# A change to a kernel

A Trainium2 kernel in raw Bass. Each change is traced through the code before it is run; then its result is given, and at the end why.

## The inputs

The reference program's inputs, by name, type and shape:

~~~text
L0_attn_x: float32 [8, 512, 256]
L0_attn_qw: float32 [256, 256]
L0_attn_qb: float32 [256]
L0_attn_kw: float32 [256, 256]
L0_attn_vw: float32 [256, 256]
L0_attn_vb: float32 [256]
L0_attn_ow: float32 [256, 256]
L0_attn_ob: float32 [256]
L0_attn_lna_w: float32 [256]
L0_attn_lnb_w: float32 [256]
L0_attn_lnc_w: float32 [16]
L0_attn_lnd_w: float32 [16]
L0_attn_lqw: float32 [16, 16]
L0_attn_lqb: float32 [16]
L0_attn_lkw: float32 [16, 16]
L0_attn_lkb: float32 [16]
L0_attn_lvw: float32 [16, 16]
L0_attn_lvb: float32 [16]
L0_ffn_router_weight: float32 [32, 256]
L0_ffn_router_bias: float32 [32]
L0_ffn_gate_w: float32 [32, 128, 256]
L0_ffn_up_w: float32 [32, 128, 256]
L0_ffn_down_w: float32 [32, 256, 128]
L0_ffn_shared_gate_w: float32 [256, 256]
L0_ffn_shared_up_w: float32 [256, 256]
L0_ffn_shared_down_w: float32 [256, 256]
~~~

## The kernel

This version passes the check below. Parts that the changes do not touch are left out, as marked.

~~~python
import itertools
from contextlib import ExitStack
import numpy as np
import concourse.bass as bass
from concourse import mybir
F32 = mybir.dt.float32
BF16 = mybir.dt.bfloat16
I32 = mybir.dt.int32
U16 = mybir.dt.uint16
U32 = mybir.dt.uint32
ALU = mybir.AluOpType
ACT = mybir.ActivationFunctionType
AX = mybir.AxisListType
P = 128
BATCH, CTX, D = 8, 512, 256
HEADS, HD = 16, 16
ROWS = 16
TOKENS = BATCH * CTX
TT = TOKENS // P
REST = (CTX - ROWS) // ROWS
E, I, TOPK = 32, 128, 4
GROUPS, GSIZE, TOPG = 4, 8, 2
PAIRS = TOKENS * TOPK
# ... lines 24 to 28 left out
ROUTE_SCALE = 2.5
CAP = TOKENS + P
SPARE = E * CAP
CAP_TILES = CAP // P
USED_MOST = (PAIRS + E * (P - 1)) // P
# ... lines 34 to 41 stand in the diff
FIXED = 137
PART = 11
LATER = [(a, a + PART) for a in range(FIXED, USED_MOST, PART)]
assert LATER[-1][1] == USED_MOST
MOVES = 4
RING = MOVES * TOPK
NARROW = 26
def place_of(u):
    return u % (RING // 2) if u < RING + RING // 2 else u % RING
def before_in_place(u):
    return [v for v in range(max(u - RING, 0), u) if place_of(v) == place_of(u)][-1:]
# ... lines 53 to 56 left out
MOVED = [[n for n in range(TT - 1) if move_of(n) == m] for m in range(MOVES)]
ROW = D + 1
PITCH = D + 16
EARLY = 32
assert EARLY <= (PARTS[1][1] - 1) * TOPK - E * (P - 1) // P
# ... lines 62 to 70 stand in the diff
ADD_IN_LOOP = {3: 13, 6: 14, 7: 15}
ATT_STEPS = 4 + 6 * ITERATIONS - 1 + 2
LOGIT_STEPS = [4 + 6 * it + 2 for it in range(ITERATIONS)]
ROOTS = [1, 1, *GROUPS_OF_TILES[0:4]]
LAST_KEYS = 4 + 6 * (ITERATIONS - 1) + 3
SHARED = TT // 2
# ... lines 77 to 181 left out
def build_program(nc, x, qkvo, gate_up, down, sh_gate_up, sh_down, router, rows, cols, local, out,
                  tokens_dram, pairs_dram):
    ctx = ExitStack()
    with ctx:
        def sb(name, shape, dt=F32):
            return ctx.enter_context(nc.sbuf_tensor(name, shape, dt))
        def sem(name):
            return ctx.enter_context(nc.semaphore(name))
        two_banks = [ctx.enter_context(nc.psum_tensor(f"two_banks{i}", [P, 2, 512], F32)) for i in range(4)]
        bank = [two_banks[i // 2][:, i % 2, :] for i in range(8)]
# ... lines 192 to 195 left out
        x_sb = sb("x_sb", [P, TT, D])
# ... lines 197 to 207 left out
        prefix = [by_expert(sum(spans), k) for k in range(len(PARTS))]
# ... lines 209 to 221 left out
        wts = sb("wts", [P, TT, TOPK])
        slot_i = sb("slot_i", [P, TT * TOPK], I32)
        pause = sb("pause", [P, TT * TOPK], BF16)
        pair_ids = sb("pair_ids", [P, TT * TOPK], I32)
        used = sb("used", [1, 4], I32)
        tables = sb("tables", [1, 2, TABLE], I32)
        chunk = sb("chunk", [P, 3, E + 1])
        blank_at = sb("blank_at", [1, E], I32)
        first_slot = sb("first_slot", [P, E])
# ... lines 231 to 236 left out
        work = routing[:, 4 * TT * E:].rearrange("p (m n) -> p m n", m=3)
        def piece(k, n=1):
            return scratch[:, k * TT * E:(k + n) * TT * E]
        sc3 = piece(0).rearrange("p (t e) -> p t e", e=E)
        sel = piece(1)
        hot_0 = piece(2)[:, 0:E // 2].bitcast(BF16)
        tmp3 = work[:, 0, :].rearrange("p (t e) -> p t e", e=E)
        def att(k, n=1):
            return scratch[:, 2 * TT * E + TT * E // 2 + k * D:2 * TT * E + TT * E // 2 + (k + n) * D]
        work_flat = work[:, :, :].rearrange("p m n -> p (m n)")
        def att_w(k, n=1):
            return work_flat[:, k * D:(k + n) * D]
# ... lines 249 to 255 stand in the diff
        iota_g = sb("iota_g", [P, GROUPS])
        iota_u = sb("iota_u", [P, 2])
        ecol = sb("ecol", [P, 8])
        loopb = sb("loopb", [P, 26 * D])
        def lb(k, n=1):
            return loopb[:, k * D:(k + n) * D]
        xg = lb(0, 17)[:, 0:RING * PITCH].rearrange("p (r d) -> p r d", d=PITCH)
        more = work[:, 1:3, :].rearrange("p a n -> p (a n)")
        yb = [more[:, k * D:(k + 1) * D] for k in range(OUTS)]
# ... lines 265 to 270 stand in the diff
        xnT_0 = att(2).rearrange("p (c t) -> p c t", c=KC)
        pair_hid_0 = lb(18).rearrange("p (m t) -> p m t", m=2)
        xg_last = lb(19, 5)[:, 0:TOPK * PITCH].rearrange("p (r d) -> p r d", d=PITCH)
        pair_hid = lb(19, 4).rearrange("p (m t) -> p m t", m=2)
        table_out = sb("table_out", [P, 16])
# ... lines 276 to 280 left out
        batch_mask = sb("batch_mask", [P, 2, ROWS])
        spread = att_mem_b[:, 0:4 * P].rearrange("p (g a t) -> p g a t", g=4, a=4)
        local_sb = sb("local_sb", [P, 3, HD])
        blockw = lb(23, 3).rearrange("p (m h d) -> p m h d", m=6, d=HD)[:, 0:3]
        ones_f = lb(23, 3)[:, 4 * P:5 * P]
        at_a, at_b, at_c = att(0), att(1), att(2)
        staged_w = sb("staged_w", [P, 2, KC, 2 * I])
        at_d = staged_w[:, 0, 0, :]
        inT = att(3, 2).rearrange("p (m c t) -> p m c t", m=2, c=KC)
        at_T = att(5).rearrange("p (c t) -> p c t", c=KC)
        late_work = att(5)[:, 0:3 * E].rearrange("p (m n) -> p m n", m=3)
# ... lines 292 to 299 left out
        stop_i = sb("stop_i", [P, 1], I32)
# ... lines 301 to 334 left out
        moved = [sem(f"moved{r}") for r in range(RING)]
# ... lines 336 to 339 left out
        xg_in = [sem(f"xg_in{r}") for r in range(RING)]
        scattered = [sem(f"scattered{k}") for k in range(OUTS)]
# ... lines 342 to 345 left out
        hid_ready = sem("hid_ready")
# ... lines 347 to 349 left out
        gate_done = sem("gate_done")
        up_done = sem("up_done")
        pair_silu_done = sem("pair_silu_done")
        pair_hid_ready = sem("pair_hid_ready")
        pair_y_done = sem("pair_y_done")
# ... lines 355 to 360 stand in the diff
        stored = sem("stored")
        turn_ps = [bank[0][:, 0:D].rearrange("p (c t) -> p c t", c=KC),
                   bank[1][:, 0:D].rearrange("p (c t) -> p c t", c=KC)]
        diff_ps = bank[1][:, D:D + 1]
        early_turn_ps = [bank[0 if n % 2 == 0 and n < LATE_TURNS else 7][:, 0:D].rearrange("p (c t) -> p c t", c=KC)
                         for n in range(TT)]
        logit_ps = [bank[4], bank[5]]
        late_logit_ps = bank[7][:, D:2 * D]
        rank_ps = [bank[1][:, 0:8 * E], bank[1][:, 8 * E:16 * E], bank[1][:, 0:15 * E], bank[5][:, D:D + E]]
# ... lines 370 to 375 stand in the diff
        gate_ps, up_ps = bank[2], bank[3]
        pair_y_ps = bank[6].rearrange("p (i d) -> p i d", i=2)
        logit_0_ps = bank[7][:, D:D + E]
        gate_0_ps, up_0_ps = bank[4][:, 0:D], bank[4][:, D:2 * D]
        pair_y_0_ps = bank[5][:, 0:D]
        def y_ps(u):
            return bank[6 + u % 2][:, 0:D]
        x_rest = x[:, ROWS:CTX, :].rearrange("b (q j) d -> q b (j d)", j=REST)
        out_rest = out[:, ROWS:CTX, :].rearrange("b (q j) d -> q b (j d)", j=REST)
        pair_tiles = pairs_dram.rearrange("(p t k) d -> p t (k d)", t=TT, k=TOPK)
# ... lines 386 to 388 left out
        def _(sp):
            sp.dma_start(x_sb[:, 0, :], x[:, 0:ROWS, :]).then_inc(att_x_in, 16)
            sp.dma_start(row_sb[:, 0:FIRST_ROWS], rows[:, 0:FIRST_ROWS].to_broadcast([P, FIRST_ROWS])).then_inc(ob_in, 16)
            for g, (a, b) in enumerate(GROUPS_OF_TILES):
                sp.dma_start(x_sb[:, a:b, :].rearrange("p j d -> p (j d)"),
# ... lines 394 to 396 left out
                elif g == 2:
                    sp.dma_start(row_sb[:, FIRST_ROWS:], rows[:, FIRST_ROWS:].to_broadcast([P, ROW_LEN - FIRST_ROWS])
                                 ).then_inc(small_in, 16)
                elif g == 3:
# ... lines 401 to 409 left out
            sp.wait_ge(slots_ready, len(PARTS))
# ... lines 411 to 414 left out
            sp.wait_ge(pair_added, 10)
# ... lines 416 to 418 left out
            sp.wait_ge(up_done, SHARED - 2)
            sp.wait_ge(pair_added, KEPT_IN_XNT)
            sp.dma_start(gu_w[:, 26:E - 2], gate_up[:, 26:E - 2]).then_inc(gu_in[1], 16)
            sp.wait_ge(up_done, SHARED)
# ... lines 423 to 427 left out
            def make_blank(e):
                if e == 0:
                    sp.wait_ge(blanks_known, 1)
                first = e // EIDS * EIDS
                if first not in blanks_at:
                    _, blanks_at[first] = nc.values_load_multi_w_load_instructions(
                        blank_at[0:1, first:first + EIDS], engines=(mybir.EngineType.SP,), min_val=0, max_val=SPARE - P,
                        skip_runtime_bounds_check_because="a slot of an expert that is followed by P or more rows of its own")
                sp.dma_start(slots_dram[bass.ds(blanks_at[first][e % EIDS], P), :], blank[:, :]).then_inc(blanked, 16)
            rows_at = {}
            def load_row(u):
                first = u // EIDS * EIDS
                if first not in rows_at:
                    _, rows_at[first] = nc.values_load_multi_w_load_instructions(
                        tables[0:1, 1, first:first + EIDS], engines=(mybir.EngineType.SP,), min_val=0,
                        max_val=SPARE, skip_runtime_bounds_check_because="clamped to the spare rows where the table is made")
                return rows_at[first][u % EIDS]
            def load_tile(u):
                r = place_of(u)
                for v in before_in_place(u):
                    sp.wait_ge(x_turned, v + 1)
                    sp.wait_ge(scattered[v % OUTS], 16 * (v // OUTS + 1))
# ... lines 450 to 455 stand in the diff
                for k in range(TOPK):
                    sp.wait_ge(moved[move_of(n) * TOPK + k], 16 * (MOVED[move_of(n)].index(n) + 1))
            for u in range(FIXED):
# ... lines 459 to 470 stand in the diff
                    load_tile(u)
            slots = sp.value_load(used[0:1, 0:1], min_val=0, max_val=USED_MOST)
            used_parts(sp, slots, part)
# ... lines 474 to 497 stand in the diff
            made = [0]
            def const(ins):
                made[0] += 1
                ins.then_inc(consts_made, 1)
# ... lines 502 to 514 left out
            const(pool.memset(ones_b[:, :], 1.0))
            for mask, n, width in ((head_mask, HEADS // 2, HD), (quad_mask, 4, 32)):
                const(pool.memset(mask[:, :], 1.0))
                const(pool.affine_select(mask[:, :], mask[:, :], [[-width, n]], ALU.is_ge, 0.0, base=0,
                                         channel_multiplier=1))
                const(pool.affine_select(mask[:, :], mask[:, :], [[width, n]], ALU.is_ge, 0.0, base=width - 1,
# ... lines 521 to 523 left out
            pool.iota(blank[:, D:ROW].bitcast(I32), [[0, 1]], base=PAIRS, channel_multiplier=0).then_inc(blank_made, 1)
# ... lines 525 to 527 left out
            for g in range(4):
                q = batch_mask[32 * g:32 * g + 32]
                const(pool.affine_select(q[:, 0, :], q[:, 0, :], [[0, ROWS]], ALU.is_ge, MASKED, base=ROWS - 1,
                                         channel_multiplier=-1))
                const(pool.affine_select(q[:, 1, :], q[:, 1, :], [[0, ROWS]], ALU.is_ge, MASKED, base=-ROWS,
# ... lines 533 to 551 left out
            def move(n):
                t = (n + 1) % TT
                if t == 0:
                    pool.wait_ge(slots_ready, len(PARTS) + 1)
                else:
                    pool.wait_ge(slots_ready, 1 + [a <= t < b for a, b in PARTS].index(True))
                pool.wait_ge(staged, 2 * n + 2)
                if n >= NARROW:
                    for k in range(TOPK):
                        pool.wait_ge(moved[move_of(n - MOVES) * TOPK + k], 16 * (MOVED[move_of(n - MOVES)].index(n - MOVES) + 1))
# ... lines 562 to 569 left out
            def scatter(u):
                pool.wait_ge(y_ready, u + 1)
                pool.indirect_dma_start(out=pairs_dram,
# ... lines 573 to 575 left out
                                        oob_is_err=False).then_inc(scattered[u % OUTS], 16)
# ... lines 577 to 584 left out
            def part(a, b):
                for u in range(a, b):
                    scatter(u)
                for k in range(OUTS):
                    pool.wait_ge(scattered[k], 16 * len(range(k, b, OUTS)))
# ... lines 590 to 592 left out
        def _(act):
# ... lines 594 to 619 left out
            def stage(n):
# ... lines 621 to 625 left out
                if n < TT - 1:
                    for k in range(TOPK):
                        wait_if(act, moved[r + k], 16 * MOVED[move_of(n)].index(n))
                else:
                    act.wait_ge(pair_y_done, SHARED)
                act.activation(rows_of[:, :, 0:D], x_sb[:, t, :].unsqueeze(1).to_broadcast([P, TOPK, D]),
                               ACT.Identity, bias=shift[:, t:t + 1], scale=rstd[:, t:t + 1]).then_inc(staged, 1)
                act.activation(rows_of[:, :, D:ROW].rearrange("p r a -> p (r a)").bitcast(I32),
                               pair_ids[:, t * TOPK:(t + 1) * TOPK], ACT.Copy).then_inc(staged, 1)
            def work(step):
                for kind, j in fill(FILL_ACT, step):
# ... lines 637 to 647 left out
                    elif kind == "C":
# ... lines 649 to 652 left out
                        else:
                            act.wait_ge(logits_done, b - 1 if j < len(PARTS) else TT)
# ... lines 655 to 669 left out
                    elif kind == "E":
                        load_table(ACT.Exp)
                        act.wait_ge(att_exp, 2 * j + 1)
                        act.activation(prob, prob, ACT.Exp, scale=float(HD) ** -0.5).then_inc(att_exp, 1)
# ... lines 674 to 692 left out
            def gate(u):
                act.wait_ge(gu_done, u + 1)
                wait_if(act, hid_ready, u - 1)
                act.activation(silu[:, u % 2, 0:I], bank[2 + u % 2][:, 0:I], ACT.Silu).then_inc(silu_done, 1)
            def keep_y(u):
                act.wait_ge(y_done, u + 1)
                wait_if(act, scattered[u % OUTS], 16 * (u // OUTS))
                act.activation(yb[u % OUTS], y_ps(u), ACT.Copy).then_inc(y_ready, 1)
            def part(a, b):
                keep_x(a)
                keep_x(a + 1)
                for u in range(a, b):
# ... lines 705 to 711 left out
                    if u == SHARE_STEP:
                        act.wait_ge(gate_done, SHARED + 1)
# ... lines 714 to 721 left out
        def _(pe):
            pe.wait_ge(consts_made, 4)
            turned = [0]
            def turn(n):
# ... lines 726 to 730 left out
                elif n >= 2:
# ... lines 732 to 736 left out
            def logits(n, o):
                pe.wait_ge(xnT_ready, n + 1)
                for c in range(KC):
                    ins = pe.matmul(o, xnT[:, n, c, :] if n < TT - 1 else xnT_0[:, c, :], rt_w[:, c, :], start=(c == 0), stop=(c == KC - 1),
                                    skip_group_check=True)
                ins.then_inc(logits_done, 1)
            def logits_of_tile(n):
# ... lines 744 to 752 left out
                part, at = [(k, n + 1 - a) for k, (a, b) in enumerate(PARTS) if a <= n + 1 < b][0]
                logits(n, logit_ps[part][:, at * E:(at + 1) * E])
            def rank(part):
                pe.wait_ge(hot_ready, part + 1)
                if part < len(PARTS):
                    a, b = PARTS[part]
                    pe.matmul(rank_ps[part], ones_b[:, :], prefix[part][:, :, 0:b - a].rearrange("p e t -> p t e"), start=True,
                              stop=False, skip_group_check=True)
                    ins = pe.matmul(rank_ps[part], lower[:, :], hot[part][:, :, 1:].rearrange("p e t -> p t e"), start=False,
                                    stop=True, skip_group_check=True)
# ... lines 763 to 768 stand in the diff
                ins.then_inc(rank_done, 1)
            def gate_or_up(i, weights, o):
                q, m = divmod(i, 2)
                n = wide(i)
                for c in range(KC):
# ... lines 774 to 776 left out
            def gate_up_of_first():
                pe.wait_ge(xnT_ready, TT)
                for part, o, done in ((0, gate_0_ps, gate_done), (I, up_0_ps, up_done)):
                    for m in range(2):
                        for c in range(KC):
                            ins = pe.matmul(o[:, m * P:(m + 1) * P], sgu_w[:, m, c, part:part + I], xnT_0[:, c, :],
                                            start=(c == 0), stop=(c == KC - 1))
                    ins.then_inc(done, 1)
            def down_of_first():
                pe.wait_ge(pair_hid_ready, SHARED + 1)
# ... lines 787 to 789 left out
            def work(step):
                for kind, j in fill(FILL_PE, step):
                    if kind == "T":
                        turn(j)
                    elif kind == "L":
# ... lines 795 to 797 left out
                    elif kind == "X":
# ... lines 799 to 801 left out
                    elif kind == "Y":
                        turn_table(1)
                    elif kind == "G":
# ... lines 805 to 823 left out
            def turn_table(nth):
                pe.wait_ge(ecol_ready, nth)
# ... lines 826 to 918 left out
            def gate_up_of(u):
                pe.wait_ge(xT_ready, u + 1)
                pe.wait_ge(weights_staged, u + 1)
                if u == 0:
                    pe.wait_ge(pair_silu_done, SHARED)
                elif u == 1:
                    pe.wait_ge(pair_hid_ready, SHARED)
                wait_if(pe, hid_ready, u - 1)
# ... lines 927 to 931 left out
            def down_of(u, eid):
                pe.wait_ge(hid_ready, u + 1)
                if u == 0:
                    pe.wait_ge(dn_in[0], 64)
                    pe.wait_ge(dn_in[1], 16)
                    pe.wait_ge(pair_kept, SHARED)
# ... lines 938 to 942 left out
            def part(a, end):
# ... lines 944 to 978 left out
        def _(dve):
            done = [0]
            def seq(ins):
                done[0] += 1
                ins.then_inc(dve_seq, 1)
                dve.wait_ge(dve_seq, done[0])
# ... lines 985 to 991 left out
            def shifts(a, b):
                root()
                dve.scalar_tensor_tensor(shift[:, a:b], mv[:, a:b, 0:1].rearrange("p t a -> p (t a)"), -1.0,
                                         rstd[:, a:b], ALU.mult, ALU.mult).then_inc(norm_ready, 1)
# ... lines 996 to 1019 left out
            def chosen(a, b, nth, work):
                n = b - a
                TG = n * GROUPS
                dve.wait_ge(scores_done, nth)
# ... lines 1024 to 1054 left out
                for d, c in enumerate(wins, 1):
                    seq(dve.tensor_tensor(beats[:, :, 0:GROUPS - d], beats[:, :, 0:GROUPS - d], c, ALU.add))
                    seq(dve.tensor_tensor(beats[:, :, d:GROUPS], beats[:, :, d:GROUPS], c, ALU.subtract))
                yield
                seq(dve.tensor_scalar(small[:, 5, 0:TG], small[:, 1, 0:TG], float(GROUPS - TOPG), None, ALU.is_ge))
                seq(dve.tensor_tensor(s8, s8, small[:, 5, 0:TG].unsqueeze(2).to_broadcast([P, TG, GSIZE]), ALU.mult))
# ... lines 1061 to 1064 left out
                seq(dve.memset(top8[:, a:b, TOPK:], HUGE))
                masked = work[:, 0, 0:n * E].rearrange("p (t e) -> p t e", e=E)
# ... lines 1067 to 1072 left out
                else:
                    k = nth - 1
                    if k:
                        dve.tensor_copy(hot[k][:, :, 0], prefix[k - 1][:, :, spans[k - 1] // E - 1])
                    seq(dve.tensor_scalar(hot[k][:, :, 1:], masked.rearrange("p t e -> p e t"), -HUGE, None, ALU.is_equal))
                    dve.tensor_tensor_scan(prefix[k].rearrange("p e t -> p (e t)"), resets[k].rearrange("p e t -> p (e t)"),
                                           hot[k].rearrange("p e t -> p (e t)"), 0.0, ALU.mult, ALU.add
                                           ).then_inc(hot_ready, 1)
                yield
            def slots_of(a, b, nth, counts, start, chosen_of):
                n = b - a
                placed_ab = placed3[:, a:b]
                dve.wait_ge(rank_done, nth)
                seq(dve.tensor_tensor(placed_ab, counts.rearrange("p (t e) -> p t e", e=E),
                                      start[:, :].unsqueeze(1).to_broadcast([P, n, E]), ALU.add))
                seq(dve.tensor_tensor(placed_ab, chosen_of, placed_ab, ALU.mult))
                yield
                for t in range(a, b):
                    ins = dve.max(top8[:, t, :], placed3[:, t, :])
                seq(ins)
# ... lines 1093 to 1099 stand in the diff
                                                                                   hot[k][:, :, 1:].rearrange("p e t -> p t e")))
                      for k in range(len(PARTS))]
            pieces.append(itertools.chain(chosen(0, 1, len(PARTS) + 1, late_work),
                                          slots_of(0, 1, len(PARTS) + 1, rank_ps[-1], next_slot,
                                                   hot_0[:, :].unsqueeze(1))))
# ... lines 1105 to 1110 stand in the diff
            before, taken = chunk[:, 0, :], chunk[:, 1, :]
            def passed_by_early():
                passed, steps = e_row[:, 5, :], e_row[:, 6, :]
                seq(dve.tensor_tensor(passed, ends, iota_u[:, 0:1].to_broadcast([P, E]), ALU.is_le))
                seq(dve.tensor_tensor(steps, passed, step, ALU.mult))
                dve.tensor_reduce(ecol[:, 4:5], passed, AX.X, ALU.add)
# ... lines 1117 to 1122 stand in the diff
            def early_table():
                seq(dve.tensor_tensor_scan(ends, chunk[:, 2, 0:E], counts, 0.0, ALU.add, ALU.add))
                seq(dve.tensor_scalar(step, counts, -1.0, float(CAP_TILES), ALU.mult, ALU.add))
                seq(dve.tensor_scalar(before[:, 1:], ends, float(EARLY), None, ALU.min))
                seq(dve.tensor_tensor(taken[:, 0:E], before[:, 1:], before[:, 0:E], ALU.subtract))
                passed_by_early()
                seq(dve.tensor_tensor(ecol[:, 1:2], ecol[:, 6:7], iota_u[:, 0:1], ALU.add))
                dve.tensor_scalar(ecol[:, 1:2], ecol[:, 1:2], float(SPARE // P), None, ALU.min).then_inc(ecol_ready, 1)
            def keep_early_table():
                dve.wait_ge(table_turned, 1)
# ... lines 1133 to 1175 stand in the diff
                seq(dve.scalar_tensor_tensor(ecol[:, 2:4], ecol[:, 6:8], taken[:, 0:1], iota_u[:, :], ALU.add, ALU.add))
                dve.tensor_scalar(ecol[:, 2:4], ecol[:, 2:4], -float(EARLY), float(SPARE // P), ALU.add, ALU.min
                                  ).then_inc(ecol_ready, 1)
            def keep_late_table():
                dve.wait_ge(table_turned, 2)
                late = TABLE - P
                dve.tensor_copy(tables[0:1, 0, EARLY:P], table_ps[:, 0, EARLY:])
                dve.tensor_copy(tables[0:1, 0, P:], table_ps[:, 1, 0:late])
                dve.tensor_scalar(tables[0:1, 1, EARLY:P], table_ps[:, 2, EARLY:], float(P), None, ALU.mult)
                dve.tensor_scalar(tables[0:1, 1, P:], table_ps[:, 3, 0:late], float(P), None, ALU.mult
# ... lines 1186 to 1190 left out
            def statistic(k):
# ... lines 1192 to 1194 left out
                elif k in (1, 4):
# ... lines 1196 to 1198 left out
                elif k == 2:
                    shifts(a, b)
                elif k == 6:
                    shifts(*GROUPS_OF_TILES[2])
                else:
                    seq(dve.tensor_scalar(var_e[:, a:b], mv[:, a:b, 1:2].rearrange("p t a -> p (t a)"), EPS, None, ALU.add))
                    newton(rstd[:, a:b], var_e[:, a:b], half_root[:, 0:b - a])
                    dve.scalar_tensor_tensor(shift[:, a:b], mv[:, a:b, 0:1].rearrange("p t a -> p (t a)"), -1.0,
                                             rstd[:, a:b], ALU.mult, ALU.mult).then_inc(norm_ready, 1)
# ... lines 1208 to 1223 left out
            def add_pair(j):
                dve.wait_ge(pair_kept, j + 1)
                dve.wait_ge(staged, 2 * min(2 * j + 2, TT - 1))
                if j < SHARED - 1:
                    x_of = x_sb[:, 2 * j + 1:2 * j + 3, :].rearrange("p t d -> p (t d)")
                    dve.tensor_tensor(x_of, x_of, pair_kept_in[j], ALU.add).then_inc(pair_added, 1)
                else:
                    dve.tensor_tensor(x_sb[:, TT - 1, :], x_sb[:, TT - 1, :], pair_kept_in[j], ALU.add).then_inc(pair_added, 1)
            def work(step):
# ... lines 1233 to 1346 left out
            for it in range(ITERATIONS):
# ... lines 1348 to 1362 left out
                dve.tensor_tensor(prob3, prob3, per_row(hst[:, 0, :]), ALU.subtract).then_inc(att_exp, 1)
# ... lines 1364 to 1380 left out
            to_pe(dve.copy_predicated(att_out[:, 2, :], stop_i[:, 0:1].to_broadcast([P, D]), att_out[:, 1, :]))
# ... lines 1382 to 1390 left out
            dve.scalar_tensor_tensor(shift[:, 0:1], mv[:, 0, 0:1], -1.0, rstd[:, 0:1], ALU.mult, ALU.mult
                                     ).then_inc(norm_ready, 1)
            work(ATT_STEPS)
            sum4 = small[:, 6, 0:TT]
            def weights(part):
                h, part = divmod(part, 3 * TOPK + 2)
                a, b = HALVES[h]
                k, op = divmod(part, 3)
                if k < TOPK and op == 0:
                    seq(dve.tensor_tensor(tmp3[:, a:b], placed3[:, a:b], top8[:, a:b, k:k + 1].to_broadcast([P, b - a, E]),
                                          ALU.is_equal))
                elif k < TOPK and op == 1:
                    seq(dve.tensor_tensor(tmp3[:, a:b], tmp3[:, a:b], sc3[:, a:b], ALU.mult))
                elif k < TOPK:
                    seq(dve.tensor_reduce(wts[:, a:b, k:k + 1], tmp3[:, a:b], AX.X, ALU.add))
                elif op == 0:
                    seq(dve.tensor_reduce(sum4[:, a:b], wts[:, a:b, :], AX.X, ALU.add))
                    seq(dve.tensor_scalar(sum4[:, a:b], sum4[:, a:b], 1e-20, None, ALU.add))
                else:
                    seq(dve.reciprocal(sum4[:, a:b], sum4[:, a:b]))
                    seq(dve.tensor_scalar(sum4[:, a:b], sum4[:, a:b], ROUTE_SCALE, None, ALU.mult))
                    seq(dve.tensor_tensor(wts[:, a:b, :], wts[:, a:b, :],
                                          sum4[:, a:b].unsqueeze(2).to_broadcast([P, b - a, TOPK]), ALU.mult))
            def hidden(u):
                dve.wait_ge(silu_done, u + 1)
# ... lines 1416 to 1421 stand in the diff
                    first = u // EIDS * EIDS
                    if first not in ids:
                        if first == 0:
                            dve.wait_ge(tables_ready, 1)
                        elif first == EARLY:
# ... lines 1427 to 1442 left out
                for u in range(a, end):
# ... lines 1444 to 1455 left out
                    if u == SHARE_STEP + 1:
                        dve.wait_ge(pair_silu_done, SHARED + 1)
                        dve.wait_ge(up_done, SHARED + 1)
                        dve.tensor_tensor(pair_hid_0.rearrange("p m t -> p (m t)"), pair_hid_0.rearrange("p m t -> p (m t)"),
                                          up_0_ps, ALU.mult).then_inc(pair_hid_ready, 1)
                    elif u == ADD_FIRST:
                        dve.wait_ge(pair_y_done, SHARED + 1)
                        dve.wait_ge(staged, 2 * TT)
# ... lines 1464 to 1485 stand in the diff
    a = {n.replace("L0_attn_", "").replace("L0_ffn_", ""): np.asarray(v) for n, v in inputs.items()}
    def chunked(w):
        w = w.reshape(*w.shape[:-2], -1, P, w.shape[-1])
        return np.ascontiguousarray(np.moveaxis(w, -2, 0))
    gate_up = np.concatenate([a["gate_w"], a["up_w"]], axis=1).transpose(0, 2, 1)
# ... lines 1491 to 1511 left out
    pairs_dram = nc.dram_tensor("pairs_dram", (PAIRS, D), F32).ap()
# ... lines 1513 to 1515 left out
~~~

## The check

Each version is built for the chip and then run in the instruction-level simulator with its race detector on. The run must end, and the outputs must be finite and agree with the reference within bounds. A version can fail by a data race, a semaphore race, a deadlock, NaN or inf, wrong values, a read of memory that it has not written, or a refusal by the build. The simulator fills memory that was never written with NaN and refuses most reads of bytes that still belong to an earlier tile.

## Change 1, to the kernel above

~~~diff
--- before.py
+++ after.py
@@ -34,8 +34,8 @@
 GROUPS_OF_TILES = [(1, 5), (5, 9), (9, 17), (17, 25), (25, 32)]
 PARTS = [(1, 9), (9, 17), (17, 32)]
 HALVES = [(0, 16), (16, 32)]
-OUT_GROUPS = [(0, 1), (1, 9), (9, 17), (17, 25), (25, 28), (28, 30), (30, 32)]
-LOADS = 8
+OUT_GROUPS = [(1, 9), (9, 17), (17, 19), (0, 1), (19, 25), (25, 28), (28, 30), (30, 32)]
+LOADS = TT - 18
 N_CONSTS = 32
 MAGIC = float(0x5f3759df)
 HUGE = 3e38
@@ -62,9 +62,14 @@
 OUTS = 8
 EIDS = 4
 TABLE = 160
-FULL_LEAST = -(-(PAIRS - E * (P - 1)) // P)
-BLANK_FROM, BLANK_EVERY = 34, 2
-assert EARLY < BLANK_FROM and BLANK_FROM + BLANK_EVERY * (E - 1) < FULL_LEAST
+BLANKS_AT = [5 + e * (EARLY - 6) // (E - 1) for e in range(E)]
+STAGES = [16, 24, TT]
+DONE_BY = [(TOPK * P * t + E * (P - 1)) // P for t in STAGES[:-1]]
+IN_LOOP = 18
+SUM_FROM = 100
+SUM_ORDER = [*range(1, IN_LOOP + 1), 0, *range(IN_LOOP + 1, TT)]
+EARLY_LOADS = 5
+assert STAGES[0] == PARTS[1][1] - 1 and DONE_BY[-1] < FIXED and SUM_FROM + IN_LOOP * TOPK // 2 <= FIXED
 SOON = {29: 1, 30: 3, 31: 9}
 RANK_STEP = 2
 STAGE_IN_LOOP = {0: 29, 2: 30, 3: 31}
@@ -249,7 +254,7 @@
         load4 = gu_w[:, 0:2 * LOADS].rearrange("p (s e) c i -> p s (e c i)", s=LOADS
                                                ).rearrange("p s (k d) -> p s k d", k=TOPK)
         small = sb("small", [P, 7, TT * GROUPS // 2])
-        e_row = sb("e_row", [P, 9, E])
+        e_row = sb("e_row", [P, 10, E])
         top8 = sb("top8", [P, TT, 8])
         lower = sb("lower", [P, P], BF16)
         ones_b = sb("ones_b", [P, P], BF16)
@@ -265,6 +270,8 @@
         silu = att(0).rearrange("p (r n) -> p r n", r=2)
         hid = att(1).rearrange("p (r n) -> p r n", r=2)
         xT = att(3, 2).rearrange("p (r c t) -> p r c t", r=2, c=KC)
+        early4 = [flat.rearrange("p (k d) -> p k d", k=TOPK) for flat in (piece(0), sel, work[:, 0, :], lb(17, 4), lb(21, 4))]
+        assert len(early4) == EARLY_LOADS
         pair_silu = lb(17, 2)
         pair_kept_in = [xnT[:, 2 * j:2 * j + 2].rearrange("p n c t -> p (n c t)") for j in range(KEPT_IN_XNT)] + [
             att_w(0, 2), att_w(2, 2), lb(24, 2), lb(17)]
@@ -355,6 +362,7 @@
         pair_kept = sem("pair_kept")
         pair_added = sem("pair_added")
         parts_scattered = sem("parts_scattered")
+        early_in = [sem(f"early_in{s}") for s in range(EARLY_LOADS)]
         pairs_in = [sem(f"pairs_in{s}") for s in range(LOADS)]
         added = sem("added")
         tile_summed = sem("tile_summed")
@@ -370,6 +378,7 @@
         total_ps = bank[1][:, 15 * E:16 * E]
         last_total_ps = bank[5][:, D + E:D + 2 * E]
         early_total_ps = bank[1][:, 0:E]
+        mid_total_ps = bank[7][:, D + E:D + 2 * E]
         table_ps = bank[1][0:1, :].rearrange("p (k n) -> p k n", k=4)
         att_ps = [bank[4], bank[5], bank[0], bank[5]]
         qkv_ps = [bank[5][:, 0:D], bank[5][:, D:2 * D], bank[4][:, 0:D]]
@@ -450,6 +459,24 @@
                 if not before_in_place(u):
                     sp.wait_ge(moved[r], 16 * len(MOVED[r // TOPK]))
                 sp.dma_start(xg[:, r, 0:ROW], slots_dram[bass.ds(load_row(u), P), 0:ROW]).then_inc(xg_in[r], 16)
+            def store(a, b):
+                if a == 0:
+                    sp.dma_start(out[:, 0:ROWS, :], x_sb[:, 0, :]).then_inc(stored, 16)
+                else:
+                    sp.dma_start(out_rest[:, :, (a - 1) * D:(b - 1) * D],
+                                 x_sb[:, a:b, :].rearrange("p j d -> p (j d)")).then_inc(stored, 16)
+            def load_rows(q):
+                if q == 0:
+                    sp.wait_ge(hid_ready, SUM_FROM - EARLY)
+                    sp.wait_ge(pair_added, SHARED + 1)
+                if q < IN_LOOP:
+                    if q >= EARLY_LOADS:
+                        sp.wait_ge(tile_summed, q - EARLY_LOADS + 1)
+                    sp.dma_start(early4[q % EARLY_LOADS].rearrange("p k d -> p (k d)"), pair_tiles[:, SUM_ORDER[q], :]
+                                 ).then_inc(early_in[q % EARLY_LOADS], 16)
+                else:
+                    sp.dma_start(load4[:, q - IN_LOOP].rearrange("p k d -> p (k d)"), pair_tiles[:, SUM_ORDER[q], :]
+                                 ).then_inc(pairs_in[q - IN_LOOP], 16)
             sp.wait_ge(tables_ready, 1)
             last = PARTS[1][1] - 2
             for n in range(last - MOVES + 1, last + 1):
@@ -459,12 +486,24 @@
                 if u == EARLY:
                     sp.wait_ge(moved_last, 16 * TOPK)
                     sp.wait_ge(tables_ready, 2)
-                if u == FULL_LEAST:
                     sp.wait_ge(blanked, 16 * E)
                 load_tile(u)
-                e, rest = divmod(u - BLANK_FROM, BLANK_EVERY)
-                if 0 <= e < E and rest == 0:
-                    make_blank(e)
+                for e in range(E):
+                    if BLANKS_AT[e] == u:
+                        make_blank(e)
+                q, rest = divmod(u - DONE_BY[0] - RING + 1, 2)
+                if q >= 0 and rest == 0:
+                    load_rows(q)
+            loaded = (FIXED - DONE_BY[0] - RING) // 2 + 1
+            for q in range(loaded, STAGES[0]):
+                load_rows(q)
+            store(*OUT_GROUPS[0])
+            for k in range(OUTS):
+                sp.wait_ge(scattered[k], 16 * len(range(k, DONE_BY[1], OUTS)))
+            for q in range(STAGES[0], IN_LOOP):
+                load_rows(q)
+            sp.wait_ge(tile_summed, OUT_GROUPS[1][1] - 1)
+            store(*OUT_GROUPS[1])
             def part(a, b):
                 rows_at.clear()
                 for u in range(a, b):
@@ -474,24 +513,11 @@
             sp.wait_ge(parts_scattered, 1)
             for k in range(OUTS):
                 sp.wait_ge(scattered[k], 16 * len(range(k, FIXED, OUTS)))
-            def store(a, b):
-                if a == 0:
-                    sp.dma_start(out[:, 0:ROWS, :], x_sb[:, 0, :]).then_inc(stored, 16)
-                else:
-                    sp.dma_start(out_rest[:, :, (a - 1) * D:(b - 1) * D],
-                                 x_sb[:, a:b, :].rearrange("p j d -> p (j d)")).then_inc(stored, 16)
-            for n in range(TT):
-                if n >= LOADS:
-                    sp.wait_ge(tile_summed, n - LOADS + 1)
-                sp.dma_start(load4[:, n % LOADS].rearrange("p k d -> p (k d)"), pair_tiles[:, n, :]
-                             ).then_inc(pairs_in[n % LOADS], 16)
-                for a, b in OUT_GROUPS:
-                    if b == n - LOADS + 1:
-                        store(a, b)
-            for a, b in OUT_GROUPS:
-                if b > TT - LOADS:
-                    sp.wait_ge(tile_summed, b)
-                    store(a, b)
+            for q in range(IN_LOOP, TT):
+                load_rows(q)
+            for a, b in OUT_GROUPS[2:]:
+                sp.wait_ge(tile_summed, SUM_ORDER.index(b - 1) + 1)
+                store(a, b)
             sp.wait_ge(stored, 16 * len(OUT_GROUPS))
         @block.gpsimd
         def _(pool):
@@ -763,6 +789,9 @@
                     if part:
                         ins = pe.matmul(early_total_ps if part == 1 else total_ps, ones_b[:, :], prefix[part][:, :, b - a],
                                         start=True, stop=True, skip_group_check=True)
+                    if part == len(PARTS) - 1:
+                        ins = pe.matmul(mid_total_ps, ones_b[:, :], prefix[part][:, :, STAGES[1] + 1 - a], start=True,
+                                        stop=True, skip_group_check=True)
                 else:
                     pe.matmul(rank_ps[part], lower[:, :], hot_0[:, :], start=True, stop=True, skip_group_check=True)
                     ins = pe.matmul(last_total_ps, ones_b[:, :], hot_0[:, :], start=True, stop=True, skip_group_check=True)
@@ -1093,7 +1122,6 @@
                 dve.tensor_scalar(slot_i[:, a * TOPK:b * TOPK].rearrange("p (t k) -> p t k", k=TOPK), top8[:, a:b, 0:TOPK],
                                   -1.0, None, ALU.add).then_inc(slots_ready, 1)
                 yield
-            passed2 = e_row[:, 5:9, :].rearrange("p k e -> p (k e)")
             placed = sel
             placed3 = placed.rearrange("p (t e) -> p t e", e=E)
             pieces = [itertools.chain(chosen(*PARTS[k], k + 1, early_work), slots_of(*PARTS[k], k + 1, rank_ps[k], first_slot,
@@ -1105,6 +1133,7 @@
             def next_of(part):
                 next(pieces[part])
             def know_next():
+                dve.tensor_copy(e_row[:, 8, :], mid_total_ps)
                 seq(dve.tensor_tensor(next_slot[:, :], total_ps, first_slot[:, :], ALU.add))
             total, number, counts, ends, step = (e_row[:, k, :] for k in range(5))
             number = number.bitcast(I32)
@@ -1117,6 +1146,7 @@
                 seq(dve.tensor_reduce(ecol[:, 6:7], steps, AX.X, ALU.add))
                 seq(dve.tensor_scalar(ecol[:, 0:1], ecol[:, 4:5], float(E - 1), None, ALU.min))
             def early_counts():
+                dve.tensor_copy(e_row[:, 7, :], early_total_ps)
                 seq(dve.tensor_copy(number, early_total_ps))
                 seq(dve.tensor_scalar(number, number, 7, None, ALU.logical_shift_right))
                 seq(dve.tensor_copy(counts, number))
@@ -1133,43 +1163,46 @@
                 dve.tensor_copy(tables[0:1, 0, 0:EARLY], table_ps[:, 0, 0:EARLY])
                 dve.tensor_scalar(tables[0:1, 1, 0:EARLY], table_ps[:, 1, 0:EARLY], float(P), None, ALU.mult
                                   ).then_inc(tables_ready, 1)
-            late_ends, late_step = small[:, 4, :], small[:, 5, :]
-            late_n, late_from = passed2[:, 0:2 * E], passed2[:, 2 * E:4 * E]
-            late_passed = small[:, 0:2, :]
-            late_steps = small[:, 2:4, :]
+            spare = small[:, :, :].rearrange("p a n -> p (a n)")
+            late_work_2 = att(5)
+            L = len(STAGES) * E
+            counted = e_row[:, 7:10, :].rearrange("p a e -> p (a e)")
+            edges, late_steps = late_work_2[:, 0:L + E], spare[:, 0:2 * L].rearrange("p (c j) -> p c j", j=L)
+            late_ends, late_step = e_row[:, 1:4, :].rearrange("p a e -> p (a e)"), e_row[:, 4:7, :].rearrange("p a e -> p (a e)")
+            late_number, late_n = spare[:, 2 * L:3 * L].bitcast(I32), spare[:, 3 * L:4 * L]
+            late_passed = spare[:, 2 * L:4 * L].rearrange("p (c j) -> p c j", j=L)
             def late_table():
                 seq(dve.tensor_tensor(total, last_total_ps, next_slot[:, :], ALU.add))
                 dve.tensor_scalar(blank_at[0:1, :], total[0:1, :], -1.0, None, ALU.add).then_inc(blanks_known, 1)
                 yield
-                whole, all_of = late_n[:, 0:E], late_n[:, E:]
-                for over, dst in ((0, whole), (P - 1, all_of)):
-                    seq(dve.scalar_tensor_tensor(number, total, float(over), first_slot[:, :], ALU.add, ALU.subtract))
-                    seq(dve.tensor_scalar(number, number, 7, None, ALU.logical_shift_right))
-                    seq(dve.tensor_copy(dst, number))
+                seq(dve.tensor_tensor(counted[:, 2 * E:], total, first_slot[:, :], ALU.subtract))
+                seq(dve.tensor_scalar(late_number, counted, float(P - 1), None, ALU.add))
+                seq(dve.tensor_scalar(late_number, late_number, 7, None, ALU.logical_shift_right))
+                dve.tensor_copy(edges[:, 0:E], taken[:, 0:E])
+                seq(dve.tensor_copy(edges[:, E:], late_number))
                 yield
-                dve.tensor_copy(late_from[:, 0:E - 1], taken[:, 1:E])
-                dve.tensor_scalar(late_from[:, E - 1:E], whole[:, 0:1], -float(E * CAP_TILES), None, ALU.add)
-                dve.tensor_copy(late_from[:, E:2 * E - 1], whole[:, 1:])
-                dve.memset(late_from[:, 2 * E - 1:], 0.0)
-                dve.tensor_tensor(late_step[:, 0:E], whole, taken[:, 0:E], ALU.subtract)
-                seq(dve.tensor_tensor(late_step[:, E:], all_of, whole, ALU.subtract))
-                for h in range(2):
-                    ins = dve.tensor_tensor_scan(late_ends[:, h * E:(h + 1) * E], chunk[:, 2, 0:E],
-                                                 late_step[:, h * E:(h + 1) * E], 0.0, ALU.add, ALU.add)
+                seq(dve.tensor_tensor(late_n, edges[:, E:], edges[:, 0:L], ALU.subtract))
+                for a in range(0, L, E):
+                    ins = dve.tensor_tensor_scan(late_ends[:, a:a + E], chunk[:, 2, 0:E], late_n[:, a:a + E], 0.0, ALU.add, ALU.add)
                 seq(ins)
-                seq(dve.tensor_scalar(late_ends[:, E:], late_ends[:, E:], late_ends[:, E - 1:E], None, ALU.add))
+                for a in range(E, L, E):
+                    seq(dve.tensor_scalar(late_ends[:, a:a + E], late_ends[:, a:a + E], late_ends[:, a - 1:a], None, ALU.add))
                 yield
-                seq(dve.tensor_scalar(used[0:1, 0:1], late_ends[0:1, 2 * E - 1:], float(EARLY), None, ALU.add))
-                seq(dve.scalar_tensor_tensor(late_step, late_from, float(CAP_TILES), late_n, ALU.add, ALU.subtract))
+                seq(dve.tensor_scalar(used[0:1, 0:1], late_ends[0:1, L - 1:], float(EARLY), None, ALU.add))
+                seq(dve.scalar_tensor_tensor(late_step, edges[:, 1:L + 1], float(CAP_TILES), edges[:, E:], ALU.add, ALU.subtract))
+                for a in range(E, L, E):
+                    dve.tensor_scalar(late_step[:, a - 1:a], late_step[:, a - 1:a], -float(E * CAP_TILES), None, ALU.add)
                 for c in range(2):
                     ins = dve.tensor_scalar(late_passed[:, c, :], late_ends, iota_u[:, c:c + 1], -float(EARLY),
                                             ALU.subtract, ALU.is_le)
                 seq(ins)
                 yield
-                seq(dve.tensor_tensor(late_steps, late_passed, late_step.unsqueeze(1).to_broadcast([P, 2, 2 * E]), ALU.mult))
+                seq(dve.tensor_tensor(late_steps, late_passed, late_step.unsqueeze(1).to_broadcast([P, 2, L]), ALU.mult))
                 dve.tensor_reduce(ecol[:, 4:6], late_passed, AX.X, ALU.add)
                 seq(dve.tensor_reduce(ecol[:, 6:8], late_steps, AX.X, ALU.add))
-                seq(dve.tensor_scalar(ecol[:, 0:2], ecol[:, 4:6], float(E), -float(E), ALU.is_ge, ALU.mult))
+                dve.tensor_scalar(ecol[:, 0:2], ecol[:, 4:6], float(E), -float(E), ALU.is_ge, ALU.mult)
+                seq(dve.tensor_scalar(ecol[:, 2:4], ecol[:, 4:6], float(2 * E), -float(E), ALU.is_ge, ALU.mult))
+                seq(dve.tensor_tensor(ecol[:, 0:2], ecol[:, 0:2], ecol[:, 2:4], ALU.add))
                 seq(dve.tensor_tensor(ecol[:, 4:6], ecol[:, 4:6], ecol[:, 0:2], ALU.add))
                 seq(dve.tensor_scalar(ecol[:, 0:2], ecol[:, 4:6], float(E - 1), None, ALU.min))
                 yield
@@ -1416,6 +1449,21 @@
                 wait_if(dve, y_done, u - 1)
                 dve.tensor_tensor(hid[:, u % 2, 0:I], silu[:, u % 2, 0:I], bank[2 + u % 2][:, I:2 * I], ALU.mult
                                   ).then_inc(hid_ready, 1)
+            def add_rows(q, k):
+                t = SUM_ORDER[q]
+                if q < IN_LOOP:
+                    arrived, row_of, nth = early_in[q % EARLY_LOADS], early4[q % EARLY_LOADS][:, k, :], q // EARLY_LOADS + 1
+                else:
+                    arrived, row_of, nth = pairs_in[q - IN_LOOP], load4[:, q - IN_LOOP, k, :], 1
+                if k == 0:
+                    dve.wait_ge(arrived, 16 * nth)
+                else:
+                    dve.wait_ge(added, q // 2 * 2 * (TOPK - 1) + 2 * (k - 1) + q % 2 + 1)
+                ins = dve.scalar_tensor_tensor(x_sb[:, t, :], row_of, wts[:, t, k:k + 1], x_sb[:, t, :], ALU.mult, ALU.add)
+                if k < TOPK - 1:
+                    ins.then_inc(added, 1)
+                else:
+                    ins.then_inc(tile_summed, 1)
             def part(a, end):
                 ids = {}
                 def stage_weights(u):
@@ -1464,22 +1512,17 @@
                         dve.tensor_tensor(x_sb[:, 0, :], x_sb[:, 0, :], pair_y_0_ps, ALU.add).then_inc(pair_added, 1)
                     if 14 <= u < 14 + 2 * (3 * TOPK + 2):
                         weights(u - 14)
+                    elif SUM_FROM <= u < SUM_FROM + IN_LOOP * TOPK // 2:
+                        pair, k = divmod(u - SUM_FROM, TOPK)
+                        for q in (2 * pair, 2 * pair + 1):
+                            add_rows(q, k)
             part(0, FIXED)
             slots = dve.value_load(used[0:1, 0:1], min_val=0, max_val=USED_MOST)
             used_parts(dve, slots, part)
-            for n in range(0, TT, 2):
+            for pair in range(IN_LOOP // 2, TT // 2):
                 for k in range(TOPK):
-                    for i, m in enumerate((n, n + 1)):
-                        if k == 0:
-                            dve.wait_ge(pairs_in[m % LOADS], 16 * (m // LOADS + 1))
-                        else:
-                            dve.wait_ge(added, n * (TOPK - 1) + 2 * (k - 1) + i + 1)
-                        ins = dve.scalar_tensor_tensor(x_sb[:, m, :], load4[:, m % LOADS, k, :],
-                                                       wts[:, m, k:k + 1], x_sb[:, m, :], ALU.mult, ALU.add)
-                        if k < TOPK - 1:
-                            ins.then_inc(added, 1)
-                        else:
-                            ins.then_inc(tile_summed, 1)
+                    for q in (2 * pair, 2 * pair + 1):
+                        add_rows(q, k)
 def kernel(**inputs):
     import concourse.bacc as bacc
     from concourse.bass_utils import run_bass_kernel_spmd
~~~

### Trace

1. Hunks in order.
   - Constants: OUT_GROUPS reordered, LOADS = 14, BLANKS_AT, STAGES, DONE_BY, IN_LOOP, SUM_FROM, SUM_ORDER.
   - e_row: 9 to 10 rows.
   - early4: five row buffers over piece(0), sel, work[:,0], lb(17,4), lb(21,4).
   - Semaphores: early_in[5], and pairs_in 8 to 14.
   - mid_total_ps in bank 7, columns 288:320.
   - SP: store, load_rows, earlier blanks, and summing loads inside and after the fixed loop.
   - PE: one matmul in rank(2).
   - DVE: count copies, late_table over 96 entries, add_rows in the loop and in the tail.

2. Constants. PAIRS = 16384, CAP_TILES = 33, USED_MOST = 20448//128 = 159. DONE_BY = [12256//128, 16352//128] = [95, 127]. STAGES[0] = 16 = 17-1, 127 < 137, and 100 + 36 = 136 <= 137. All terms of the new assert hold. BLANKS_AT runs from 5 to 31. e_row grows by 128 bytes. The semaphore lists grow by 11.

3. Do the stage counts mean what DONE_BY assumes? Rank adds whole earlier tiles through prefix and earlier partitions through `lower`, so slots are tile-major and an expert's first c16 rows come from tiles 1..16. `early_total_ps` takes prefix[1] column 8, which is tiles 1..16. The new matmul takes column 24+1-17 = 8 of prefix[2], which is the carry plus tiles 17..24. Both counts match.

4. late_table. edges = [taken, ceil16, ceil24, ceil_all], 128 columns inside att(5), which has 256. n_i = edges[i+32] - edges[i].
   - The step at entry i must be 33 + edges[i+1] - edges[i] - n_i = 33 + edges[i+1] - edges[i+32], which is what `edges[:, 1:L + 1], float(CAP_TILES), edges[:, E:]` gives.
   - At i = 31 and 63 the expert wraps and -1056 is added by the `a - 1` loop. At i = 95 it is not added, so a passed end gives at least 1056 and clamps to SPARE//P.
   - Passed counts 0..96 lose 32 at >=32 and again at >=64. 96 becomes 32, then min gives 31. The index is correct.

5. Does late_table overwrite something live? small holds 448 columns. late_steps is 0:192, late_number 192:288, late_n 288:384, late_passed 192:384, and sum4 starts at 384. late_number is last read into edges and late_n by the scans, both behind `seq` before late_passed is written. late_ends (e_row 1..3) and late_step (4..6) cover only early-table rows whose work is finished; 7, 8, 9 hold the counts. late_work shares att(5), but chosen(0) ends before. xT is att(3), att(4). The yields number five before and five after, so hidden callers stay in step.

6. Blanks now come before u = 32. Can they hit a row being loaded? They write 128 rows from total-1, past the expert's last row, while tiles u < 32 are full tiles of c16. Moves write below total. These are disjoint. Tiles with blanks are read from u = 32 on, after `sp.wait_ge(blanked, 16 * E)`. All moves are covered too: places 0..7 wait at u = 0..7, places 8..15 at u = 24..31, and moved_last at 32.

7. Can `make_blank(0)` at u = 5 hang? SP has issued tiles 0..5 and waits blanks_known, which late_table's first piece gives. If DVE needs hidden(6) first, this is a cycle. rank(3) seems tied to RANK_STEP = 2, but the DVE lines that call the pieces are left out. This stays an open risk, not a finding.

8. Loads in the loop. q = 0 falls at u-110 = 0. load_tile(103..110) has waited on scattered for v = 87..94, all eight semaphores, so scatters 0..94 are complete, as 95 demands. The reads of pair_tiles for tiles 1..16 meet later scatters only at other rows. Move scatters into slots_dram already overlap row loads in the same dynamic way.

9. Buffers of early4. weights uses sc3, placed3 and tmp3 at u = 14..41; q = 0 waits hid_ready >= 68, after those. `pair_added >= SHARED + 1` covers lb(17), lb(24,2), att_w and pair_hid. xg_last was drained at u = 32. yb lies in work[:,1:3], xg in lb(0,17). All are free. ADD_FIRST must be at most 100 for DVE to supply pair_added; its value is left out.

10. DVE against SP for deadlock. Pair p starts at DVE u = 100+4p and needs q = 2p+1, issued at SP u = 112+4p after scatter v = 96+4p. DVE has already produced hidden(100+4p).
    - First: p = 0 needs scatter 96.
    - Middle: p = 2 needs q = 5, which waits tile_summed 1, given at u = 103.
    - p = 6: q = 13 waits tile_summed 9, pair 4, ended at u = 119, before 124.
    - Last: p = 8 at u = 132 needs q = 16, 17, after scatters 0..126; hidden(126) is done.

    The loop gives loaded = 26//2+1 = 14, so q = 14, 15 follow. No cycle arises here.

11. Semaphores. early_in[q%5] gets its next DMA only after tile_summed q-4, which follows DVE's wait, so one DMA is in flight per semaphore. scattered[k] is guarded by keep_y in the same way. `added` is waited at 6*(q//2) + 2(k-1) + q%2 + 1: pair 1, k = 1, q = 2 gives 7, its own increment.

12. Stores. OUT_GROUPS[0] = (1,9) needs tile_summed 8, and q = 15 waited 11. (9,17) waits 16, reached at u = 131. (17,19) waits 18, (0,1) waits 19, (19,25) waits 25. The stored total is 8*16. The tail uses load4 slots 0..13 in gu_w 0:28 after parts_scattered, once each.

13. mid_total_ps in bank 7. It overlaps late_logit_ps, but rank(2) waits hot_ready 3, which follows all score reads of tiles 17..31. The turns for n <= 30 are evacuated before their logits. Its start flag clears bits only, and no bank 7 group is open in PE order. The `ins` of this matmul carries rank_done, and the Trainium skill says matmuls complete in order, so total_ps is covered too. The remaining question is DVE's read in know_next against a PE write to bank 7 (turn of tile 0, logit_0, y_ps(1)): by the skill's PSUM page, one bank and quadrant at once is a collision. If know_next precedes tile 0's norm_ready, turn(31) is ordered after it. Its call site is left out.

14. Weighing. Table arithmetic, buffer reuse, counts and the loop's wait graph all close. The riskiest new access is the load into early4 with its read in the fixed loop, closed by `sp.wait_ge(hid_ready, SUM_FROM - EARLY)`, the pair_added wait and scattered 87..94. Left over are the bank 7 read, the blank at u = 5 and the value of ADD_FIRST, all resting on left-out lines. The forecast is a pass.

Verdict before the run: it passes the check (chance of passing: 75 in 100).

### Result

The version passed the check.

## Why change 1 passed

A near version failed with a data race:

~~~text
RaceCondition: Single-core race (core 0)
WRITE(loopb) without proper synchronization with prior op WRITE(loopb) that updates early_in3 to 48, but this WRITE only waited on early_in3 >= 32. Both are SDMA packets (numbered per (queue, engine) ring, over the whole run, in the order their producers registered them): prior is packets on HWDGE queue of SP (qSPDynamicHW) engines 0,1,2,3,4,5,6,7,8,9,10,11,12,13,14,15 (#205 on engine 0); current is packets on HWDGE queue of SP (qSPDynamicHW) engines 0,1,2,3,4,5,6,7,8,9,10,11,12,13,14,15 (#206 on engine 0): same ring (engine 0), but no packet from #205 up to (not including) #206 carries DMB or [cut]
[cut]
~~~

From that version to this one:

~~~diff
--- before.py
+++ after.py
@@ -495,5 +495,5 @@
                 if q >= 0 and rest == 0:
                     load_rows(q)
-            loaded = (FIXED - DONE_BY[0] - RING + 1) // 2
+            loaded = (FIXED - DONE_BY[0] - RING) // 2 + 1
             for q in range(loaded, STAGES[0]):
                 load_rows(q)
~~~

The easiest place to break is the seam between the row loads issued inside the fixed loop and those issued after it. In the loop, `divmod(u - DONE_BY[0] - RING + 1, 2)` is `divmod(u - 110, 2)`. The last trip, u = 136, gives q = 13, so q = 0..13 are issued there.

`loaded = (FIXED - DONE_BY[0] - RING) // 2 + 1` is 26 // 2 + 1 = 14, so `for q in range(loaded, STAGES[0])` issues only 14 and 15. Each q is loaded once. A buffer is reused only after `sp.wait_ge(tile_summed, q - EARLY_LOADS + 1)`, which shows that its previous rows were consumed.

The near version's `(FIXED - DONE_BY[0] - RING + 1) // 2` is 27 // 2 = 13, so q = 13 went out twice. Its semaphore is early_in3 and its buffer is `lb(17, 4)`, inside loopb. Loads 3, 8 and 13 bring early_in3 to 16, 32 and 48. The repeat waits only for tile_summed 9, the sum of q = 8, and that sum had waited for early_in3 at 32.

This is the message's WRITE against WRITE, prior to 48, waited 32. The message supplies the rule that the second write must be ordered after the first. The Trainium skill's DMA page agrees that one queue or ring does not order two DMAs and that the full completion count does.

The trace in hindsight. The forecast was right. Step 10 decided it with "The loop gives loaded = 26//2+1 = 14, so q = 14, 15 follow", and step 11 with the one DMA in flight per early semaphore. Neither says that 13 would issue a load twice.

Recounted: DONE_BY [95, 127], the scatters 87..94 on all eight semaphores, pair 6 against tile_summed 9, and the table entries at 31 and 63. 

Steps 7, 9 and 13 rested on left-out lines. In the simulator the pass settles the blank at u = 5 (no deadlock), the supply of pair_added before the sums, and the bank 7 read in `know_next` (no race reported). It settles nothing about the chip.

To carry over. When a static loop issues numbered DMAs and a tail continues them, compute the last number from the loop's last trip and check that the tail starts one above it. A repeated load can pass the same consumer wait again with its first copy still in flight.
